# A change to a kernel

A Trainium2 kernel in raw Bass. Each change is traced through the code before it is run; then its result is given, and at the end why.

## The inputs

From the reference program:

~~~python
kernel_name = 'mk_conv_seq_d2_conv_nchw64_d1e6c0'
~~~

The reference program's inputs, by name, type and shape:

~~~text
x: float32 [16, 64, 128, 128]
L0_conv_lpf: float32 [7]
L1_conv_fg_w1: float32 [16, 64]
L1_conv_fg_w2: float32 [64, 16]
L1_conv_q_w: float32 [64, 64]
L1_conv_q_b: float32 [64]
L1_conv_sr1_w: float32 [64, 64, 8, 8]
L1_conv_sr1_b: float32 [64]
L1_conv_ln1_g: float32 [64]
L1_conv_ln1_b: float32 [64]
L1_conv_kv1_w: float32 [64, 128]
L1_conv_kv1_b: float32 [128]
L1_conv_sr2_w: float32 [64, 64, 16, 16]
L1_conv_sr2_b: float32 [64]
L1_conv_ln2_g: float32 [64]
L1_conv_ln2_b: float32 [64]
L1_conv_kv2_w: float32 [64, 128]
L1_conv_kv2_b: float32 [128]
L1_conv_dw_w: float32 [64, 1, 3, 3]
L1_conv_proj_w: float32 [64, 64]
L1_conv_proj_b: float32 [64]
~~~

## The kernel

This version passes the check below. Parts that the changes do not touch are left out, as marked.

~~~python
from contextlib import ExitStack
import numpy as np
import concourse.bass as bass
from concourse import mybir
F32 = mybir.dt.float32
BF16 = mybir.dt.bfloat16
ALU = mybir.AluOpType
ACT = mybir.ActivationFunctionType
AX = mybir.AxisListType
B, C, S = 16, 64, 128
NPIX = S * S
HALF = NPIX // 2
# ... lines 13 to 28 stand in the diff
class Queue:
    def __init__(self, sem):
        self.sem, self.count, self.ops, self.seen = sem, 0, [], {}
    def wait(self, *tokens):
        for t in tokens:
            if t is not None and self.seen.get(t[0], 0) < t[1]:
                self.seen[t[0]] = t[1]
                self.ops.append(lambda e, t=t: e.wait_ge(t[0], t[1]))
    def do(self, fn, *tokens, inc=True):
        self.wait(*tokens)
        if not inc:
            self.ops.append(fn)
            return None
        self.count += 1
        self.ops.append(lambda e: fn(e).then_inc(self.sem, 1))
        return (self.sem, self.count)
    def dma(self, sem, n, out, in_, *tokens):
        self.wait(*tokens)
        self.ops.append(lambda e: e.dma_start(out, in_).then_inc(sem, 16))
        return (sem, 16 * n)
# ... lines 49 to 55 stand in the diff
            return ctx.enter_context(nc.sbuf_tensor(name, shape, dt))
        def sem(name):
            return ctx.enter_context(nc.semaphore(name))
        cst = sb("cst", [128, NSMALL])
        sr1_s = sb("sr1_s", [128, 32, 64])
        sr2_s = sb("sr2_s", [128, 128, 64])
        R1 = sb("R1", [128, 10240])
        R2 = sb("R2", [128, 8448])
        Z = sb("Z", [128, C, S])
        R4 = sb("R4", [128, 8448])
# ... lines 66 to 81 stand in the diff
        MAG = R4[:, 0:66 * C].rearrange("p (k c) -> p k c", c=C)
        GATE = R4[:, 66 * C:132 * C].rearrange("p (k c) -> p k c", c=C)
        MAGT = R2[:, 0:33 * 128]
        HID = R2[0:32, 33 * 128:66 * 128]
        XF = R2[:, 0:S * C].rearrange("p (w c) -> p w c", c=C)
        XFT = R4[:, 0:64 * S].rearrange("p (v h) -> p v h", h=S)
        PB = R1[:, :].rearrange("p (b k n) -> p b k n", b=2, k=10)
        T1 = [W[:, 261 * i:261 * i + 261] for i in range(2)]
        Y = [W[0:CK, 522 + 783 * i:522 + 783 * i + 783].rearrange("p (j n) -> p j n", j=3) for i in range(2)]
        V = [R4[0:CK, 4224 + 1536 * i:5760 + 1536 * i].rearrange("p (i g n) -> p i g n", i=3, g=4) for i in range(2)]
        S1 = [W[:, 512 * i:512 * i + 512].rearrange("p (g k) -> p g k", g=4) for i in range(2)]
        SQR = [W[:, 1024 + 260 * i:1284 + 260 * i].rearrange("p (g k) -> p g k", g=4) for i in range(2)]
        SQI = [W[:, 1544 + 260 * i:1804 + 260 * i].rearrange("p (g k) -> p g k", g=4) for i in range(2)]
        A1 = [W[:, 512 * i:512 * i + 512].rearrange("p (g k) -> p g k", g=4) for i in range(2)]
        A2 = [W[:, 1024 + 512 * i:1536 + 512 * i].rearrange("p (g k) -> p g k", g=4) for i in range(2)]
# ... lines 97 to 190 stand in the diff
                    for j in range(3):
                        p = pe.do(lambda e, j=j, k=k: e.matmul(ps[0:CK, 2 + j, 0:261], lhsT=ut[:, CK * j:CK * j + CK],
                                                               rhs=T1[k], start=True, stop=True), tA[m], fB, inc=j == 2)
                    freeT[k] = p
                    tB[m] = fB = act.do(lambda e, k=k: e.activation(Y[k], ps[0:CK, 2:5, 0:261], ACT.Relu, scale=4.0),
# ... lines 196 to 210 left out
                if 0 <= m < C and m % 4 == 3:
                    gq, vb = m // 4, (m // 4) % 2
                    for i in range(3):
                        p = pe.do(lambda e, i=i, vb=vb: e.matmul(ps[:, 7, :], lhsT=dt[:, i, :],
                                                                 rhs=V[vb][:, i, :, :],
# ... lines 216 to 223 stand in the diff
            freeS, tS, tM = [lB, lB], {}, None
            freeQ = [lB, lB]
            tR, tI = {}, {}
            for n in range(17):
# ... lines 228 to 236 left out
                if m >= 0:
                    k = m % 2
                    pr = ps[:, 2 + k, 0:260].rearrange("p (g k) -> p g k", g=4)
                    pi = ps[:, 4 + k, 0:260].rearrange("p (g k) -> p g k", g=4)
                    pe.do(lambda e, k=k, pr=pr: e.matmul(pr, lhsT=c("cdft"), rhs=S1[k][:, :, 0:65],
                                                         start=True, stop=False), tS[m], fr[k], fi[k], inc=False)
                    p1 = pe.do(lambda e, k=k, pr=pr: e.matmul(pr[:, :, 1:64], lhsT=c("sdft"), rhs=S1[k][:, :, 65:128],
                                                              start=False, stop=True))
                    pe.do(lambda e, k=k, pi=pi: e.matmul(pi, lhsT=c("nsdft"), rhs=S1[k][:, :, 0:65],
                                                         start=True, stop=False), inc=False)
# ... lines 247 to 262 stand in the diff
            for grp in range(9):
                k = grp % 2
                np_ = 4 if grp < 8 else 1
                for i in range(np_):
# ... lines 267 to 301 left out
            tP, tX, tRR = {}, {}, {}
            gt = GATE.rearrange("p k c -> p c k")
            for n in range(18):
                if n < 16:
                    k, s4 = n % 2, slice(4 * n, 4 * n + 4)
# ... lines 307 to 335 left out
            lJ, lI = bJ, bI
            bk = [lT[0], lT[1]]
            tF = []
            pT = []
            for grp in range(16):
# ... lines 341 to 347 left out
                src = ps[:, 6 + k, :].rearrange("p (v h) -> p v h", h=S)
                if k:
                    bk[k] = act.do(lambda e, o=o, src=src: e.activation(o, src, ACT.Copy), p, a2, a4, tX[15])
                else:
                    bk[k] = dve.do(lambda e, o=o, src=src: e.tensor_copy(o, src), p, a2, a4, tX[15])
                tF.append(bk[k])
            lF = bk
            for i in range(8):
                for j in range(4):
# ... lines 357 to 370 stand in the diff
            a = dve.do(lambda e: e.tensor_tensor(XS[:, :], XS[:, :], ps[0:64, 0, 0:320], ALU.subtract), p)
            a = dve.do(lambda e: e.tensor_tensor(XQ[:, :], XS[:, :], XS[:, :], ALU.mult), a)
            p = pe.do(lambda e: e.matmul(ps[0:64, 1, 0:320], lhsT=c("ones64", 64), rhs=XQ[:, :], start=True, stop=True), a)
            a = dve.do(lambda e: e.tensor_scalar(XQ[:, :], ps[0:64, 1, 0:320], 1e-5, None, ALU.add), p)
            a = act.do(lambda e: e.activation(XQ[:, :], XQ[:, :], ACT.Sqrt), a)
# ... lines 376 to 381 left out
            for i, (s0, s1, n, vp, w) in enumerate(segs):
                o, _ = SMALL[f"kv{n}w"]
# ... lines 384 to 394 left out
                o9, _ = SMALL["dw"]
                for tap in range(9):
                    dx, dy = tap // 3, tap % 3
                    sc = cst[0:64, o9 + 3 * dy + dx:o9 + 3 * dy + dx + 1]
                    win = vp[:, dx:dx + w, dy:dy + w]
                    if tap == 0:
                        a = dve.do(lambda e, dst=dst, win=win, sc=sc: e.tensor_scalar(dst, win, sc, None, ALU.mult), a)
                    else:
# ... lines 403 to 417 stand in the diff
            a0 = dve.do(lambda e: e.tensor_copy(VX[:, :, :].rearrange("p a b -> p (a b)"), c("vones")))
            for i in range(2):
                dve.do(lambda e, i=i: e.tensor_copy(
                    VX[:, 4 * i:4 * i + 4, 0:16], ps[:, 2, 64 * i:64 * i + 64].rearrange("p (h d) -> p h d", h=4)), p, a0)
            for r in range(2):
# ... lines 423 to 536 stand in the diff
    def put(name, a, r0=0):
        o, w = SMALL[name]
        sm[r0:r0 + a.shape[0], o:o + a.shape[1]] = a
    n = np.arange(128)
# ... lines 541 to 544 left out
    put("ones64", np.full((64, 64), 1 / 64))
    put("cdft", np.cos(ang) * r)
    put("sdft", np.sin(ang) * r)
    put("nsdft", -np.sin(ang) * r)
# ... lines 549 to 560 stand in the diff
        vo[64 * (h % 2):64 * (h % 2) + 64, 8 + h, 16:32] = 1
    put("vones", vo.reshape(128, 384))
    lp = np.zeros(1024, np.float32)
    lp[512:519] = g["lpf"]
    put("ut", lp[512 + np.arange(261)[None, :] - 2 * n[:, None]])
    rows = np.arange(261)[:, None]
# ... lines 567 to 575 left out
    qw = np.zeros((128, 128), np.float32)
    qw[0:64, 0:64] = g["q_w"]
    qw[64:128, 64:128] = g["q_w"]
    put("qw", qw)
    for name, v in (("qb", g["q_b"]), ("sr1b", g["sr1_b"]), ("sr2b", g["sr2_b"]), ("ln1g", g["ln1_g"]),
                    ("ln1b", g["ln1_b"]), ("ln2g", g["ln2_g"]), ("ln2b", g["ln2_b"]),
                    ("k1b", g["kv1_b"][:64]), ("v1b", g["kv1_b"][64:]), ("k2b", g["kv2_b"][:64]),
                    ("v2b", g["kv2_b"][64:])):
        put(name, v.reshape(64, 1))
# ... lines 585 to 598 stand in the diff
    import concourse.bacc as _bacc
    from concourse.bass_utils import run_bass_kernel_spmd as _run
    nc = _bacc.Bacc("TRN2", target_bir_lowering=False, num_devices=1)
    arrays = host_layout(inputs)
    args = [nc.dram_tensor(k, a.shape, F32, kind="ExternalInput").ap() for k, a in arrays.items()]
    args.append(nc.dram_tensor("out_dram", (B, S, C * S), F32, kind="ExternalOutput").ap())
# ... lines 605 to 607 left out
~~~

## The check

Each version is built for the chip and then run in the instruction-level simulator with its race detector on. The run must end, and the outputs must be finite and agree with the reference within bounds. A version can fail by a data race, a semaphore race, a deadlock, NaN or inf, wrong values, a read of memory that it has not written, or a refusal by the build. The simulator fills memory that was never written with NaN and refuses most reads of bytes that still belong to an earlier tile. The race detector takes semaphore waits and drains, with what follows from them, as order. Queue order serves between TensorE's matmuls and transposes, except in the row-tile case below; on another engine it does not order a compute instruction's write after an earlier compute instruction's read, whatever the distance. It also counts as data races, when nothing orders them, two engines on one PSUM bank and 32-partition quadrant, reads included; two matmuls from different row tiles of one tiling mode into one bank and quadrant; and two Pool instructions in which different Q7 cores both read or both write the same 16 partitions, the cores being counted from each operand's start partition. A wait on an engine's compute instruction covers its earlier compute instructions. Most reads of SBUF or PSUM bytes last written under another tensor's name are refused, padding included.

## Change 1, to the kernel above

~~~diff
--- before.py
+++ after.py
@@ -13,16 +13,17 @@
 RANK = NPIX // 2
 KH = 65
 CK = 87
-STEPS = 28
+STEPS = 26
+DC, AC = 1088, 960
 BIG = 1.0e30
 SMALL = {}
 _off = 0
 for _n, _w in (("ident", 128), ("pair", 128), ("ones64", 64), ("cdft", 128), ("sdft", 128), ("nsdft", 128),
-               ("fdft", 128), ("edft", 128), ("hmask", 4), ("msel", 1280), ("vones", 384),
+               ("fdft", 128), ("edft", 128), ("vones", 384), ("phalf", 128),
                ("ut", 261), ("dt", 384), ("w1", 32), ("w2", 128), ("qw", 128), ("qb", 1),
                ("sr1b", 1), ("sr2b", 1), ("ln1g", 1), ("ln1b", 1), ("ln2g", 1), ("ln2b", 1),
                ("kv1w", 128), ("kv2w", 128), ("k1b", 1), ("v1b", 1), ("k2b", 1), ("v2b", 1),
-               ("dw", 9), ("pw", 64)):
+               ("dw", 9), ("pw", 128)):
     SMALL[_n] = (_off, _w)
     _off += _w
 NSMALL = _off
@@ -49,7 +50,7 @@
     def run(self, e):
         for op in self.ops:
             op(e)
-def program(nc, x, xh, small, sr1w, sr2w, out, nb=B):
+def program(nc, x, lev, msel, xh, small, sr1w, sr2w, out, nb=B):
     ctx = ExitStack()
     with ctx:
         def sb(name, shape, dt=F32):
@@ -66,16 +67,20 @@
         W = sb("Wk", [128, 3072])
         st = sb("st", [128, 64])
         sB = sb("sB", [128, C])
-        dg = sb("dg", [64, C])
-        ones = sb("ones", [128, 128])
+        ones = sb("ones", [64, 128])
         row = sb("row", [1, 128])
+        selk = sb("selk", [64, 3, 4, 96], BF16)
+        KST = sb("KST", [104, 4, 320], BF16)
+        identb = sb("identb", [128, 128], BF16)
         ps = ctx.enter_context(nc.psum_tensor("ps", [128, 8, 512], F32))
         def c(name, rows=128):
             o, w = SMALL[name]
             return cst[0:rows, o:o + w]
         xc = R1[:, 0:HALF]
-        junk = R4[:, 0:HALF // 2].bitcast(BF16)
-        junkf = R4[:, 0:HALF]
+        junk = R4[:, 0:DC // 2].bitcast(BF16)
+        junka = R4[:, 600:600 + AC // 2].bitcast(BF16)
+        tmp = R4[:, 1200:3248]
+        dg = R4[0:64, 3300:3364]
         XH = R2[:, 0:C * S].rearrange("p (c w) -> p c w", c=C)
         RE = R1[:, 0:C * KH].rearrange("p (c k) -> p c k", c=C)
         IM = R1[:, C * KH:2 * C * KH].rearrange("p (c k) -> p c k", c=C)
@@ -97,94 +102,139 @@
         RR = [W[:, 2048 + 512 * i:2560 + 512 * i] for i in range(2)]
         XS, XQ, XN, KK = (R2[0:64, 320 * i:320 * i + 320] for i in range(4))
         VS = R2[0:64, 1280:1664]
-        KST = R2[:, 1664:2944].rearrange("p (b k) -> p b k", b=10)
+        KS = R2[0:64, 1664:2144].bitcast(BF16).rearrange("p (l k) -> p l k", l=3)
         VX = R2[:, 2944:3328].rearrange("p (b k) -> p b k", b=12)
-        VP1 = R2[0:64, 3328:3652].rearrange("p (a b) -> p a b", a=18)
-        VP2 = R2[0:64, 3652:3752].rearrange("p (a b) -> p a b", a=10)
-        Q = [W[:, 512 * i:512 * i + 512] for i in range(2)]
-        ON = [W[:, 1024 + 512 * i:1536 + 512 * i] for i in range(2)]
-        DN = W[:, 2048:2560]
-        MX = [R2[:, 3760 + 16 * i:3776 + 16 * i].rearrange("p (a b) -> p a b", a=4) for i in range(2)]
-        s_c, s_xc, s_xh, s_out = sem("s_c"), sem("s_xc"), sem("s_xh"), sem("s_out")
+        VP1 = R2[0:64, 2144:2468].rearrange("p (a b) -> p a b", a=18)
+        VP2 = R2[0:64, 2468:2568].rearrange("p (a b) -> p a b", a=10)
+        QL = R2[:, 3328:4352].bitcast(BF16)
+        QH = sr1_s[:, 0:16, :].rearrange("p a b -> p (a b)").bitcast(BF16)
+        QM = sr1_s[:, 16:32, :].rearrange("p a b -> p (a b)").bitcast(BF16)
+        QS = [sr2_s[0:104, 64 * i:64 * i + 64, :].rearrange("p a b -> p (a b)").bitcast(BF16)
+              .rearrange("p (h n) -> p h n", h=4) for i in range(2)]
+        QS.append(R2[0:104, 4352:8448].bitcast(BF16).rearrange("p (h n) -> p h n", h=4))
+        MX = [R2[:, 2576 + 16 * i:2592 + 16 * i].rearrange("p (a b) -> p a b", a=4) for i in range(2)]
+        M8 = [R2[:, 2608 + 16 * i:2624 + 16 * i].bitcast(BF16).rearrange("p (a b c) -> p a b c", a=4, c=2)
+              for i in range(2)]
+        RD = [R2[:, 2640 + 16 * i:2656 + 16 * i].rearrange("p (a b) -> p a b", a=4) for i in range(2)]
+        RX = [R2[:, 512 * i:512 * i + 512] for i in range(2)]
+        MR = [W[0:8, 2560 + 256 * i:2816 + 256 * i].bitcast(BF16) for i in range(2)]
+        OR = [W[:, 512 * i:512 * i + 512] for i in range(2)]
+        ON = W[:, 1024:1536]
+        RS = [W[:, 1536 + 512 * i:2048 + 512 * i] for i in range(2)]
+        s_c, s_xc, s_out, s_init = sem("s_c"), sem("s_xc"), sem("s_out"), sem("s_init")
+        s_xh = [sem(f"s_xh{i}") for i in range(8)]
+        s_w1, s_w2 = sem("s_w1"), sem("s_w2")
+        s_qs = [sem(f"s_qs{i}") for i in range(3)]
+        s_m = [sem(f"s_m{i}") for i in range(2)]
         sems = [sem("s_pe"), sem("s_act"), sem("s_dve"), sem("s_pool")]
-        s_init = sem("s_init")
-        with nc.Block() as blk:
-            @blk.sync
-            def _(e):
-                e.dma_start(cst[:, :], small).then_inc(s_c, 16)
-                e.dma_start(sr1_s[:, :, :], sr1w).then_inc(s_c, 16)
-                e.dma_start(sr2_s[:, :, :], sr2w).then_inc(s_c, 16)
-                e.wait_ge(s_c, 48)
-            @blk.vector
-            def _(e):
-                e.memset(ones[:, :], 1.0).then_inc(s_init, 1)
-                e.wait_ge(s_init, 1)
-        pe, act, dve, pool = (Queue(s) for s in sems)
-        sp = Queue(None)
-        def loop(it):
-            xb = x[bass.ds(it, 1), :, :]
-            ob = out[bass.ds(it, 1), :, :]
-            xr = xb.rearrange("a c (t n) -> (a t) c n", t=2)
-            t_xc = None
+        def queues():
+            return [Queue(x) for x in sems] + [Queue(None)]
+        def load_next(sp, it, *after):
+            xr = x[bass.ds(it, 1), :, :].rearrange("a c (t n) -> (a t) c n", t=2)
             for t in range(2):
-                t_xc = sp.dma(s_xc, t + 1, xc[64 * t:64 * t + 64, :], xr[t, :, :])
-            t_xh = sp.dma(s_xh, 1, R2[:, 0:C * S], xh[bass.ds(it, 1), :, :].rearrange("a h n -> (a h) n"))
-            lo, hi, mid, cnt, g, d, mm, tt = (st[:, i:i + 1] for i in range(8))
-            pm = st[:, 8:10]
-            a = dve.do(lambda e: e.tensor_reduce(pm[:, 0:1], xc, axis=AX.X, op=ALU.max), t_xc)
-            b = dve.do(lambda e: e.tensor_reduce(pm[:, 1:2], xc, axis=AX.X, op=ALU.min))
-            sw = pe.do(lambda e: e.matmul(ps[:, 0, 0:2], lhsT=c("pair"), rhs=pm, start=True, stop=True), a, b)
-            a = dve.do(lambda e: e.tensor_tensor(st[:, 10:12], ps[:, 0, 0:2], pm, ALU.subtract), sw)
-            a1 = dve.do(lambda e: e.tensor_tensor(hi, st[:, 10:11], pm[:, 0:1], ALU.max), a)
-            a2 = dve.do(lambda e: e.tensor_tensor(lo, st[:, 11:12], pm[:, 1:2], ALU.min))
-            for _ in range(STEPS):
-                a = dve.do(lambda e: e.tensor_tensor(tt, lo, hi, ALU.add), a1, a2)
-                a = dve.do(lambda e: e.tensor_scalar(mid, tt, 0.5, None, ALU.mult), a)
-                a = dve.do(lambda e: e.tensor_scalar(junk, xc, mid, None, ALU.is_le, ALU.add, accum_out=cnt), a)
-                p = pe.do(lambda e: e.matmul(ps[:, 0, 0:1], lhsT=c("pair"), rhs=cnt, start=True, stop=True), a)
-                a = dve.do(lambda e: e.tensor_scalar(g, ps[:, 0, 0:1], float(RANK), None, ALU.is_ge), p)
-                a = dve.do(lambda e: e.tensor_tensor(d, hi, lo, ALU.subtract))
-                a = dve.do(lambda e: e.tensor_scalar(d, d, 0.5, None, ALU.mult), a)
-                a = dve.do(lambda e: e.tensor_tensor(mm, g, d, ALU.mult), a)
-                a1 = dve.do(lambda e: e.tensor_tensor(hi, hi, mm, ALU.subtract), a)
-                a = dve.do(lambda e: e.tensor_tensor(mm, d, mm, ALU.subtract))
-                a2 = dve.do(lambda e: e.tensor_tensor(lo, lo, mm, ALU.add), a)
-            a = dve.do(lambda e: e.tensor_scalar(junk, xc, hi, None, ALU.is_le, ALU.add, accum_out=cnt), a1, a2)
-            p = pe.do(lambda e: e.matmul(ps[:, 0, 0:1], lhsT=c("pair"), rhs=cnt, start=True, stop=True), a)
-            a = dve.do(lambda e: e.tensor_scalar(g, ps[:, 0, 0:1], float(RANK) + 0.5, None, ALU.is_ge), p)
-            a = dve.do(lambda e: e.tensor_scalar(junkf, xc, hi, BIG, ALU.is_le, ALU.mult))
-            a = dve.do(lambda e: e.tensor_tensor(xc, xc, junkf, ALU.add), a)
-            a = dve.do(lambda e: e.tensor_reduce(pm[:, 0:1], xc, axis=AX.X, op=ALU.min), a)
-            sw = pe.do(lambda e: e.transpose(ps[0:1, 0, 0:128], pm[:, 0:1], c("ident")), a)
-            a = dve.do(lambda e: e.tensor_copy(row[:, :], ps[0:1, 0, 0:128]), sw)
+                tok = sp.dma(s_xc, t + 1, xc[64 * t:64 * t + 64, :], xr[t, :, :], *after)
+            return tok
+        def median(pe, act, dve, pool, t_xc, bank, busy, after):
+            lo, cnt, g, mid, hi = st[:, 0:1], st[:, 1:9], st[:, 9:10], st[:, 10:11], st[:, 11:12]
+            pm, other, hs = st[:, 12:14], st[:, 14:16], st[:, 16:16 + STEPS + 1]
+            mm = st[:, 44:48]
+            P0 = lambda n, rows=128: ps[0:rows, bank, 508:508 + n]
+            for i in range(2):
+                m1 = st[:, 50 + 4 * i:54 + 4 * i]
+                for k in range(4):
+                    a = dve.do(lambda e, i=i, k=k, m1=m1: e.tensor_reduce(m1[:, k:k + 1], xc[:, 2048 * k:2048 * k + 2048],
+                                                                   axis=AX.X, op=(ALU.max, ALU.min)[i]), t_xc)
+                    yield
+                a = dve.do(lambda e, i=i, m1=m1: e.tensor_reduce(pm[:, i:i + 1], m1, axis=AX.X, op=(ALU.max, ALU.min)[i]), a)
+            sw = pe.do(lambda e: e.matmul(P0(2), lhsT=c("pair"), rhs=pm, start=True, stop=True), a, busy())
+            a = dve.do(lambda e: e.tensor_tensor(other, P0(2), pm, ALU.subtract), sw)
+            free = a
+            a1 = dve.do(lambda e: e.tensor_tensor(hi, other[:, 0:1], pm[:, 0:1], ALU.max), a)
+            a2 = dve.do(lambda e: e.tensor_tensor(lo, other[:, 1:2], pm[:, 1:2], ALU.min))
+            a = dve.do(lambda e: e.tensor_tensor(hs[:, 0:1], hi, lo, ALU.subtract), a1, a2)
+            for k in range(STEPS):
+                a = dve.do(lambda e, k=k: e.tensor_scalar(hs[:, k + 1:k + 2], hs[:, k:k + 1], 0.5, None, ALU.mult), a)
+            for k in range(STEPS):
+                b = dve.do(lambda e, k=k: e.tensor_tensor(mid, lo, hs[:, k + 1:k + 2], ALU.add), a, a2)
+                for i in range(4):
+                    o = i * (DC + AC)
+                    a = dve.do(lambda e, i=i, o=o: e.tensor_scalar(junk, xc[:, o:o + DC], mid, None, ALU.is_le, ALU.add,
+                                                                   accum_out=cnt[:, i:i + 1]), b, t_xc, after, free)
+                    s_ = act.do(lambda e, i=i, o=o: e.activation(junka, xc[:, o + DC:o + DC + AC], ACT.Sign, bias=mid,
+                                                                 scale=-1.0, accum_out=cnt[:, 4 + i:5 + i]),
+                                b, t_xc, after, free)
+                    yield
+                for i in range(8):
+                    free = p = pe.do(lambda e, i=i: e.matmul(P0(1), lhsT=c("pair" if i < 4 else "phalf"),
+                                                             rhs=cnt[:, i:i + 1], start=i == 0, stop=i == 7),
+                                     a, s_, busy(), inc=i == 7)
+                a = dve.do(lambda e: e.tensor_scalar(g, P0(1), float(RANK - 4 * AC), None, ALU.is_lt), p)
+                a = dve.do(lambda e, k=k: e.scalar_tensor_tensor(lo, g, hs[:, k + 1:k + 2], lo, ALU.mult, ALU.add), a)
+            b = dve.do(lambda e: e.tensor_tensor(hi, lo, hs[:, STEPS:STEPS + 1], ALU.add), a)
+            for i in range(8):
+                a = dve.do(lambda e, i=i: e.tensor_scalar(junk[:, 0:1024], xc[:, 1024 * i:1024 * i + 1024], hi, None,
+                                                          ALU.is_le, ALU.add, accum_out=cnt[:, i:i + 1]), b, free)
+                yield
+            for i in range(8):
+                free = p = pe.do(lambda e, i=i: e.matmul(P0(1), lhsT=c("pair"), rhs=cnt[:, i:i + 1], start=i == 0,
+                                                         stop=i == 7), a, busy(), inc=i == 7)
+            a = dve.do(lambda e: e.tensor_scalar(g, P0(1), float(RANK) + 0.5, None, ALU.is_ge), p)
+            a = None
+            for i in range(4):
+                xs = xc[:, 2048 * i:2048 * i + 2048]
+                a = dve.do(lambda e, xs=xs: e.tensor_scalar(tmp, xs, hi, BIG, ALU.is_le, ALU.mult), b, a)
+                a = pool.do(lambda e, xs=xs: e.tensor_tensor(tmp, tmp, xs, ALU.add), a)
+                yield
+                yield
+                a = dve.do(lambda e, i=i: e.tensor_reduce(mm[:, i:i + 1], tmp, axis=AX.X, op=ALU.min), a)
+                yield
+            a = dve.do(lambda e: e.tensor_reduce(pm[:, 0:1], mm, axis=AX.X, op=ALU.min), a)
+            sw = pe.do(lambda e: e.transpose(ps[0:1, bank, 384:512], pm[:, 0:1], c("ident")), a, busy())
+            a = dve.do(lambda e: e.tensor_copy(row[:, :], ps[0:1, bank, 384:512]), sw)
             a = dve.do(lambda e: e.tensor_tensor(row[:, 0:64], row[:, 0:64], row[:, 64:128], ALU.min), a)
-            sw = pe.do(lambda e: e.matmul(ps[0:64, 0, 0:1], lhsT=row[0:1, 0:64], rhs=ones[0:1, 0:1],
-                                          start=True, stop=True), a)
-            v2, q = st[0:64, 12:13], st[0:64, 13:14]
-            a = dve.do(lambda e: e.tensor_tensor(v2, ps[0:64, 0, 0:1], hi[0:64], ALU.subtract), sw)
-            a = dve.do(lambda e: e.tensor_scalar(g[0:64], g[0:64], -0.5, 0.5, ALU.mult, ALU.add))
+            yield
+            sw = pe.do(lambda e: e.matmul(P0(1, 64), lhsT=row[0:1, 0:64], rhs=ones[0:1, 0:1], start=True, stop=True),
+                       a, busy())
+            v2, q = st[0:64, 48:49], st[0:64, 49:50]
+            a = dve.do(lambda e: e.tensor_tensor(v2, P0(1, 64), hi[0:64], ALU.subtract), sw)
+            a = dve.do(lambda e: e.tensor_scalar(g[0:64], g[0:64], -0.5, 0.5, ALU.mult, ALU.add), a)
             a = dve.do(lambda e: e.tensor_tensor(v2, v2, g[0:64], ALU.mult), a)
             a = dve.do(lambda e: e.tensor_tensor(q, v2, hi[0:64], ALU.add), a)
             a = dve.do(lambda e: e.tensor_scalar(q, q, -1.0, 0.0, ALU.mult, ALU.max), a)
-            a = dve.do(lambda e: e.tensor_scalar(dg[:, :], c("ident", 64)[:, 0:64], q, None, ALU.mult), a)
-            p = pe.do(lambda e: e.matmul(ps[:, 0, 0:64], lhsT=ones[0:64, :], rhs=dg[:, :], start=True, stop=True), a)
-            t_sb = dve.do(lambda e: e.tensor_copy(sB[:, :], ps[:, 0, 0:64]), p)
+            a = dve.do(lambda e: e.tensor_scalar(dg, c("ident", 64)[:, 0:64], q, None, ALU.mult), a)
+            yield
+            p = pe.do(lambda e: e.matmul(ps[:, bank, 448:512], lhsT=ones[:, :], rhs=dg, start=True, stop=True), a, busy())
+            done.append(dve.do(lambda e: e.tensor_copy(sB[:, :], ps[:, bank, 448:512]), p))
+        done = []
+        def loop(it):
+            ob = out[bass.ds(it, 1), :, :]
+            xr = xh[bass.ds(it, 1), :, :].rearrange("a h n -> (a h) n")
+            t_xh = [sp.dma(s_xh[k], 1, R2[:, 1024 * k:1024 * k + 1024], xr[:, 1024 * k:1024 * k + 1024]) for k in range(8)]
+            t_xc = load_next(sp, it)
+            t_w1 = sp.dma(s_w1, 1, sr1_s[:, :, :], sr1w)
+            t_w2 = sp.dma(s_w2, 1, sr2_s[:, :, :], sr2w)
             add = []
             for k in range(8):
                 add.append(pool.do(lambda e, k=k: e.tensor_tensor(
                     XH[:, 8 * k:8 * k + 8, :], XH[:, 8 * k:8 * k + 8, :],
-                    sB[:, 8 * k:8 * k + 8].unsqueeze(2).to_broadcast([128, 8, 128]), ALU.add), t_sb, t_xh))
+                    sB[:, 8 * k:8 * k + 8].unsqueeze(2).to_broadcast([128, 8, 128]), ALU.add), t_xh[k]))
+            t_sb = None
             ut, dt = c("ut"), c("dt", CK).rearrange("p (j n) -> p j n", j=3)
             fA = [t_sb, None]
             fB, fC, fD = None, [None, None], None
             tA, tB, tC, tZ = {}, {}, {}, {}
-            freeT, freeY, freeV = [None, None], [None, None], [t_sb, t_sb]
+            freeT, freeY, freeV = [None, None], [None, None], [None, None]
+            done.clear()
+            med = median(pe, act, dve, pool, t_xc, 1, lambda: fA[1], add[7])
             for n in range(C + 4):
+                if n > 0:
+                    for _ in range(2):
+                        next(med, None)
                 if n < C:
-                    k = n % 2
+                    k = 0
                     p = pe.do(lambda e, n=n, k=k: e.matmul(ps[:, k, 0:261], lhsT=XH[:, n, :], rhs=ut,
                                                            start=True, stop=True), add[n // 8], fA[k])
-                    tA[n] = fA[k] = dve.do(lambda e, k=k: e.tensor_copy(T1[k], ps[:, k, 0:261]), p, freeT[k])
+                    tA[n] = fA[0] = dve.do(lambda e, n=n: e.tensor_copy(T1[n % 2], ps[:, 0, 0:261]), p, freeT[n % 2])
                 m = n - 1
                 if 0 <= m < C:
                     k = m % 2
@@ -216,8 +266,10 @@
                                                                  start=i == 0, stop=i == 2), tC[m], fD, inc=i == 2)
                     freeV[vb] = p
                     tZ[gq] = fD = dve.do(lambda e, gq=gq: e.tensor_copy(
-                        Z[:, 4 * gq:4 * gq + 4, :], ps[:, 7, :].rearrange("p (g w) -> p g w", g=4)), p)
-            lA, lB, lC, lD = fA, fB, fC, fD
+                        Z[:, 4 * gq:4 * gq + 4, :], ps[:, 7, :].rearrange("p (g w) -> p g w", g=4)), p, (s_out, 16))
+            for _ in med:
+                pass
+            lA, lB, lC, lD = [fA[0], done[0]], fB, fC, fD
             f1 = [lA[0], lA[1]]
             fr = [lB, lB]
             fi = [lB, lC[0]]
@@ -247,16 +299,16 @@
                     p2 = pe.do(lambda e, k=k, pi=pi: e.matmul(pi[:, :, 1:64], lhsT=c("cdft"), rhs=S1[k][:, :, 65:128],
                                                               start=False, stop=True))
                     freeS[k] = p2
-                    act.do(lambda e, m=m, pr=pr: e.activation(RE[:, 4 * m:4 * m + 4, :], pr, ACT.Copy), p1, t_sb)
+                    act.do(lambda e, m=m, pr=pr: e.activation(RE[:, 4 * m:4 * m + 4, :], pr, ACT.Copy), p1, done[0])
                     a = fr[k] = act.do(lambda e, k=k, pr=pr: e.activation(SQR[k], pr, ACT.Square), freeQ[k])
                     tR[m] = a
-                    b = fi[k] = dve.do(lambda e, m=m, pi=pi: e.tensor_copy(IM[:, 4 * m:4 * m + 4, :], pi), p2)
+                    b = fi[k] = dve.do(lambda e, m=m, pi=pi: e.tensor_copy(IM[:, 4 * m:4 * m + 4, :], pi), p2, done[0])
                     tI[m] = b
                     q1 = pool.do(lambda e, m=m, k=k: e.tensor_tensor(SQI[k], IM[:, 4 * m:4 * m + 4, :],
                                                                      IM[:, 4 * m:4 * m + 4, :], ALU.mult), b, lB, freeQ[k])
                     tM = freeQ[k] = pool.do(lambda e, m=m, k=k: e.tensor_tensor(
-                        MAG[:, 0:65, 4 * m:4 * m + 4].rearrange("p k g -> p g k"), SQR[k], SQI[k], ALU.add), q1, a)
-            mz = dve.do(lambda e: e.memset(MAG[:, 65:66, :], 0.0), t_sb)
+                        MAG[:, 0:65, 4 * m:4 * m + 4].rearrange("p k g -> p g k"), SQR[k], SQI[k], ALU.add), q1, a, done[0])
+            mz = dve.do(lambda e: e.memset(MAG[:, 65:66, :], 0.0), done[0])
             tq = act.do(lambda e: e.activation(MAG[:, 0:65, :], MAG[:, 0:65, :], ACT.Sqrt), tM)
             bk = [lC[1], lD]
             tT = []
@@ -357,14 +409,14 @@
                     p1 = pe.do(lambda e, i=i, j=j: e.matmul(
                         ps[0:64, 0, 0:256].rearrange("p (a b) -> p a b", a=16), lhsT=sr1_s[:, 4 * i + j, :],
                         rhs=XFT[:, j::4, i::8], start=i + j == 0, stop=i + j == 10),
-                        *lF, lI[0], inc=i + j == 10)
+                        *lF, lI[0], t_w1, inc=i + j == 10)
             for i in range(16):
                 for j in range(8):
                     p2 = pe.do(lambda e, i=i, j=j: e.matmul(
                         ps[0:64, 1, 0:64].rearrange("p (a b) -> p a b", a=8), lhsT=sr2_s[:, 8 * i + j, :],
                         rhs=XFT[:, j::8, i::16], start=i + j == 0, stop=i + j == 22),
-                        lI[1], inc=i + j == 22)
-            vz = dve.do(lambda e: e.memset(R2[0:64, 3328:3752], 0.0), *lF)
+                        lI[1], t_w2, inc=i + j == 22)
+            vz = dve.do(lambda e: e.memset(R2[0:64, 2144:2568], 0.0), *lF)
             a = dve.do(lambda e: e.tensor_scalar(XS[:, 0:256], ps[0:64, 0, 0:256], c("sr1b", 64), None, ALU.add), p1)
             a = dve.do(lambda e: e.tensor_scalar(XS[:, 256:320], ps[0:64, 1, 0:64], c("sr2b", 64), None, ALU.add), p2)
             p = pe.do(lambda e: e.matmul(ps[0:64, 0, 0:320], lhsT=c("ones64", 64), rhs=XS[:, :], start=True, stop=True), a)
@@ -403,15 +455,18 @@
                         a = dve.do(lambda e, dst=dst, win=win, sc=sc: e.scalar_tensor_tensor(
                             dst, win, sc, dst, ALU.mult, ALU.add), a)
             av = dve.do(lambda e: e.tensor_copy(VS[:, 320:384], VS[:, 256:320]), a)
-            a = dve.do(lambda e: e.tensor_copy(KST[:, :, :].rearrange("p a b -> p (a b)"), c("msel")))
-            a0 = a
+            a = dve.do(lambda e: e.tensor_copy(KS[:, 0, :], KK), av)
+            a1 = dve.do(lambda e: e.tensor_tensor(XQ, KK, KS[:, 0, :], ALU.subtract), a)
+            a = dve.do(lambda e: e.tensor_copy(KS[:, 1, :], XQ), a1)
+            a = dve.do(lambda e: e.tensor_tensor(KS[:, 2, :], XQ, KS[:, 1, :], ALU.subtract), a)
+            fK = [p1, p2]
+            fK = [(dve.sem, dve.count)] * 2
             for h in range(4):
-                o, _ = SMALL["hmask"]
-                msk = cst[0:64, o + h:o + h + 1]
-                dve.do(lambda e, h=h, msk=msk: e.tensor_scalar(KST[0:64, 2 * h:2 * h + 2, :].rearrange("p a b -> p (a b)"),
-                                                               KK[:, 0:256], msk, None, ALU.mult), a0)
-                tK = dve.do(lambda e, h=h, msk=msk: e.tensor_scalar(
-                    KST[0:64, 8 + h // 2, 64 * (h % 2):64 * (h % 2) + 64], KK[:, 256:320], msk, None, ALU.mult))
+                for l in range(3):
+                    p = pe.do(lambda e, h=h, l=l: e.matmul(ps[0:96, h % 2, 0:320], lhsT=selk[:, l, h, :],
+                                                           rhs=KS[:, l, :], start=l == 0, stop=l == 2),
+                              a, fK[h % 2], inc=l == 2)
+                tK = fK[h % 2] = act.do(lambda e, h=h: e.activation(KST[0:96, h, :], ps[0:96, h % 2, 0:320], ACT.Copy), p)
             for i in range(3):
                 p = pe.do(lambda e, i=i: e.transpose(ps[:, 2, 64 * i:64 * i + 64], VS[:, 128 * i:128 * i + 128],
                                                      c("ident", 64)[:, 0:64]), av, lJ[0], inc=i == 2)
@@ -423,114 +478,204 @@
                 tV = dve.do(lambda e, r=r: e.tensor_copy(
                     VX[64 * r:64 * r + 64, 8 + r:12:2, 0:16],
                     ps[64 * r:64 * r + 64, 2, 128:192].rearrange("p (h d) -> p h d", h=4)[:, r::2, :]))
-            qz = None
-            for k in range(2):
-                qz = pool.do(lambda e, k=k: e.memset(Q[k][64:128, :], 0.0), tX[15], p1)
-            qz2 = qz
-            NT = 32
-            bS = [tV, tK]
-            bS = [(dve.sem, dve.count), (dve.sem, dve.count)]
+            NU = 8
+            bS = [tK, (dve.sem, dve.count)]
             bM = [(dve.sem, dve.count), (dve.sem, dve.count)]
-            b6 = lF[0]
-            b7 = lF[1]
-            tQ, tN, tO, tE = {}, {}, {}, {}
-            freeQt, freeP, freeO = [qz2, qz2], [None, None], [None, None]
+            b6, b7 = lF[0], lF[1]
+            tL, tN, tE, tQm, tU, tMD, tR1 = {}, {}, {}, {}, {}, {}, {}
+            freeU, freeP, freeOR, freeRS, freeMX, freeM8, freeON, freeRD = {}, [None] * 2, [None] * 2, [None] * 2, \
+                [None] * 2, [None] * 2, None, [None] * 2
             oo, _ = SMALL["qw"]
-            kb = lambda b: KST[:, b, :]
-            hk = lambda h: (KST[:, 2 * h:2 * h + 2, :].rearrange("p a b -> p (a b)"),
-                            KST[:, 8 + h // 2, 64 * (h % 2):64 * (h % 2) + 64])
-            def project_q(t):
+            def stage(g, j):
                 nonlocal b6
-                k, v0, par = t % 2, 4 * (t // 2), t % 2
-                p = pe.do(lambda e: e.matmul(ps[0:64, 6, :], lhsT=cst[:, oo + 64 * par:oo + 64 * par + 64],
-                                             rhs=XFT[:, v0:v0 + 4, :], start=True, stop=True), b6, tF[15], tF[14])
-                tQ[t] = b6 = act.do(lambda e: e.activation(Q[k][0:64, :], ps[0:64, 6, :], ACT.Identity,
-                                                           bias=c("qb", 64)), p, freeQt[k])
-            def maxima(t, i):
+                v0, o = 16 * g + 4 * j, 512 * j
+                p = pe.do(lambda e: e.matmul(ps[:, 6, :], lhsT=c("qw"), rhs=XFT[:, v0:v0 + 4, :], start=True, stop=True),
+                          b6, lF[0], lF[1])
+                gone = [tL[u][0] for u in (2 * g - 2, 2 * g - 1) if u >= 0]
+                a = act.do(lambda e: e.activation(QH[:, o:o + 512], ps[:, 6, :], ACT.Identity, bias=c("qb")),
+                           p, p1, *gone)
+                r = RS[j % 2]
+                a = b6 = dve.do(lambda e: e.scalar_tensor_tensor(r, ps[:, 6, :], c("qb"), QH[:, o:o + 512],
+                                                                 ALU.add, ALU.subtract), a, freeRS[j % 2])
+                a = pool.do(lambda e: e.tensor_copy(QM[:, o:o + 512], r), a, *gone)
+                freeRS[j % 2] = pool.do(lambda e: e.tensor_tensor(QL[:, o:o + 512], r, QM[:, o:o + 512], ALU.subtract), a)
+                tQm[g] = freeRS[j % 2]
+            def load_unit(u):
+                g, par, k = u // 2, u % 2, u % 3
+                n = 24 * (u // 3)
+                for r, part in enumerate((QH, QH, QH, QM, QM, QL)):
+                    for h in range(4):
+                        n += 1
+                        r0 = 64 * par + 16 * h
+                        t_ = sp.dma(s_qs[k], n, QS[k][16 * r:16 * r + 16, h, :], part[r0:r0 + 16, :],
+                                    tQm[g], freeU.get(u - 3), t_w2, p2)
+                tL[u] = (t_,)
+            def maxima(u, s4, i):
+                t = 4 * u + s4
                 k, h, blk_, bq = t % 2, i % 4, i // 4, i % 2
-                q = Q[k][0:64, 128 * blk_:128 * blk_ + 128]
-                k1, k2 = hk(h)
-                pe.do(lambda e: e.matmul(ps[:, 4 + bq, 0:256], lhsT=q, rhs=k1[0:64], start=True, stop=True),
-                      tQ[t], bM[bq], inc=False)
-                p = pe.do(lambda e: e.matmul(ps[:, 4 + bq, 256:320], lhsT=q, rhs=k2[0:64], start=True, stop=True))
+                q = QS[u % 3][0:96, h, 512 * s4 + 128 * blk_:512 * s4 + 128 * blk_ + 128]
+                p = pe.do(lambda e: e.matmul(ps[:, 4 + bq, 0:320], lhsT=q, rhs=KST[0:96, h, :], start=True, stop=True),
+                          tL[u][0], tK, bM[bq])
                 bM[bq] = dve.do(lambda e: e.tensor_reduce(MX[k][:, blk_, h:h + 1], ps[:, 4 + bq, 0:320],
-                                                          axis=AX.X, op=ALU.max), p, tN.get(t - 2))
-            def lay_max(t):
+                                                          axis=AX.X, op=ALU.max), p)
+            def lay_max(u, s4):
+                nonlocal b6
+                t = 4 * u + s4
+                k = t % 2
+                a = dve.do(lambda e: e.tensor_copy(M8[k][:, :, :, 0], MX[k]), *bM, freeM8[k])
+                a = dve.do(lambda e: e.tensor_tensor(M8[k][:, :, :, 1], MX[k], M8[k][:, :, :, 0], ALU.subtract), a)
+                pb = ps[:, 6, 0:256].bitcast(BF16)
+                for i in range(4):
+                    p = pe.do(lambda e, i=i: e.transpose(pb[0:8, 128 * i:128 * i + 128],
+                                                         M8[k][:, i, :, :].rearrange("p a b -> p (a b)"), identb[:, :]),
+                              a, b6, inc=i == 3)
+                freeM8[k] = p
+                a = b6 = act.do(lambda e: e.activation(MR[k], pb[0:8, :], ACT.Copy), p, tN.get(t - 2))
+                n = 4 * (t // 2)
+                for h in range(4):
+                    n += 1
+                    tN[t] = sp.dma(s_m[k], n, QS[u % 3][96:104, h, 512 * s4:512 * s4 + 512], MR[k], a, freeU.get(u - 3))
+            def scores(t, w):
+                u, s4, k, g2 = t // 4, t % 4, t % 2, w % 2
+                for i in range(2):
+                    b_ = 2 * w + i
+                    if b_ < 8:
+                        h, c0 = b_ // 2, 128 * (b_ % 2)
+                        p = pe.do(lambda e, h=h, c0=c0, i=i: e.matmul(
+                            ps[:, 2 * g2 + i, :], lhsT=KST[:, h, c0:c0 + 128],
+                            rhs=QS[u % 3][:, h, 512 * s4:512 * s4 + 512], start=True, stop=True),
+                            tN[t], tL[u][0], bS[g2], inc=i == 1)
+                    else:
+                        for r in range(2):
+                            h = 2 * (b_ - 8) + r
+                            p = pe.do(lambda e, h=h, r=r, i=i: e.matmul(
+                                ps[64 * r:64 * r + 64, 2 * g2 + i, :], lhsT=KST[:, h, 256:320],
+                                rhs=QS[u % 3][:, h, 512 * s4:512 * s4 + 512], start=True, stop=True),
+                                bS[g2], inc=i == 1 and r == 1)
+                if w == 4:
+                    freeU[u] = p
+                tE[t] = bS[g2] = act.do(lambda e: e.activation(PB[:, k, 2 * w:2 * w + 2, :], ps[:, 2 * g2:2 * g2 + 2, :],
+                                                               ACT.Exp), p, freeP[k], done[0])
+            def weigh(t, i):
+                nonlocal b7
+                k = t % 2
+                for h in range(4):
+                    src = 2 * h + i if i < 2 else 8 + h // 2
+                    p = pe.do(lambda e, h=h, src=src: e.matmul(
+                        ps[32 * h:32 * h + 32, 7, :], lhsT=VX[:, 4 * i + h, :], rhs=PB[:, k, src, :],
+                        start=i == 0, stop=i == 2), tE[t], b7, tV, inc=i == 2 and h == 3)
+                if i == 2:
+                    freeP[k] = p
+                    tU[t] = b7 = act.do(lambda e: e.activation(OR[k], ps[:, 7, :], ACT.Copy), p, freeOR[k])
+            def denominators(t):
                 nonlocal b6
                 k = t % 2
                 for i in range(4):
-                    p = pe.do(lambda e, i=i: e.transpose(ps[0:4, 6, 128 * i:128 * i + 128], MX[k][:, i, :], c("ident")),
-                              bM[0], bM[1], b6, inc=i == 3)
-                tN[t] = b6 = dve.do(lambda e: e.tensor_copy(Q[k][64:68, :], ps[0:4, 6, :]), p)
-            def scores(t, u):
-                k, g2 = t % 2, u % 2
-                for i in range(2):
-                    p = pe.do(lambda e, i=i: e.matmul(ps[:, 2 * g2 + i, :], lhsT=kb(2 * u + i), rhs=Q[k],
-                                                      start=True, stop=True), tN[t], tQ[t], bS[g2], inc=i == 1)
-                if u == 4:
-                    freeQt[k] = p
-                tE[t] = bS[g2] = act.do(lambda e: e.activation(PB[:, k, 2 * u:2 * u + 2, :], ps[:, 2 * g2:2 * g2 + 2, :],
-                                                               ACT.Exp), p, freeP[k])
-            def weigh(t):
-                nonlocal b7
+                    p = pe.do(lambda e, i=i: e.transpose(ps[:, 6, 128 * i:128 * i + 128], OR[k][:, 128 * i:128 * i + 128],
+                                                         c("ident")), tU[t], b6, inc=i == 3)
+                b6 = dve.do(lambda e: e.reciprocal(
+                    RD[k], ps[:, 6, :].rearrange("p (a h d) -> p a h d", a=4, h=4)[:, :, :, 16]), p, tR1.get(t - 2))
+                tR1[t] = pool.do(lambda e: e.tensor_copy(
+                    RX[k].rearrange("p (a h d) -> p a h d", a=4, h=4), RD[k].unsqueeze(3).to_broadcast([128, 4, 4, 32])),
+                    b6, freeRD[k], tK)
+            def normalise(t):
+                nonlocal b6
                 k = t % 2
-                for i in range(3):
-                    for h in range(4):
-                        src = 2 * h + i if i < 2 else 8 + h // 2
-                        p = pe.do(lambda e, i=i, h=h, src=src: e.matmul(
-                            ps[32 * h:32 * h + 32, 7, :], lhsT=VX[:, 4 * i + h, :], rhs=PB[:, k, src, :],
-                            start=i == 0, stop=i == 2), tE[t], b7, inc=i == 2 and h == 3)
-                freeP[k] = p
-                a = dve.do(lambda e: e.stream_shuffle(DN, ps[:, 7, :], [16 + j % 16 for j in range(32)]), p)
-                a = dve.do(lambda e: e.reciprocal(DN, DN), a)
-                tO[t] = b7 = dve.do(lambda e: e.tensor_tensor(ON[k], ps[:, 7, :], DN, ALU.mult), a, freeO[k])
+                for i in range(4):
+                    p = pe.do(lambda e, i=i: e.matmul(
+                        ps[:, 6, 128 * i:128 * i + 128], lhsT=RX[k][:, 128 * i:128 * i + 128],
+                        rhs=c("ident"), start=True, stop=True), tR1[t], b6, inc=i == 3)
+                freeRD[k] = p
+                freeOR[k] = tMD[t] = b6 = dve.do(lambda e: e.tensor_tensor(ON, OR[k], ps[:, 6, :], ALU.mult), p, freeON)
             def project_out(t):
-                nonlocal b6
-                k, v0, par = t % 2, 4 * (t // 2), t % 2
+                nonlocal b6, freeON
+                u, s4 = t // 4, t % 4
+                w0 = 2 * (16 * (u // 2) + 4 * s4) + u % 2
                 for i in range(4):
-                    p = pe.do(lambda e, i=i: e.matmul(ps[:, 6, 64 * i:64 * i + 64], lhsT=ON[k][:, 128 * i:128 * i + 128],
-                                                      rhs=c("pw"), start=True, stop=True), tO[t], b6, inc=i == 3)
-                freeO[k] = p
-                zz = Z[:, :, 2 * v0 + par:2 * v0 + par + 7:2].rearrange("p c w -> p w c")
-                b6 = dve.do(lambda e: e.tensor_tensor(zz, ps[:, 6, 0:256].rearrange("p (w c) -> p w c", w=4), zz,
-                                                      ALU.add), p)
+                    p = pe.do(lambda e, i=i: e.matmul(ps[:, 6, 128 * i:128 * i + 128], lhsT=ON[:, 128 * i:128 * i + 128],
+                                                      rhs=c("pw"), start=True, stop=True), tMD[t], b6, inc=i == 3)
+                freeON = p
+                zz = Z[:, :, w0:w0 + 7:2].rearrange("p c w -> p w c")
+                b6 = dve.do(lambda e: e.tensor_tensor(
+                    zz, ps[:, 6, :].rearrange("p (w c) -> p w c", w=4)[:, :, 0:64], zz, ALU.add), p)
                 return b6
-            pe.wait(bS[0])
-            project_q(0)
-            for i in range(16):
-                maxima(0, i)
-            lay_max(0)
+            for j in range(4):
+                stage(0, j)
+            load_unit(0)
+            load_unit(1)
+            for s4 in range(4):
+                for i in range(16):
+                    maxima(0, s4, i)
+                lay_max(0, s4)
+            for j in range(4):
+                stage(1, j)
             last = None
+            NT = 4 * NU
             for t in range(NT + 1):
-                if t + 1 < NT:
-                    project_q(t + 1)
+                u, s4 = t // 4, t % 4
+                nu = u + 1
+                if t < NT and s4 == 0 and u + 2 < NU:
+                    load_unit(u + 2)
+                todo = [lambda i=i: maxima(nu, s4, i) for i in range(16)] if nu < NU else []
+                def some(n):
+                    for _ in range(min(n, len(todo))):
+                        todo.pop(0)()
+                for w in range(5):
+                    if t < NT:
+                        scores(t, w)
+                    some(2)
+                    if t >= 1:
+                        if w < 3:
+                            weigh(t - 1, w)
+                        if w == 3:
+                            denominators(t - 1)
+                    some(1)
+                if t < NT and u % 2 == 1 and s4 >= 2 and (u + 3) // 2 < 4:
+                    for j in (2 * (s4 - 2), 2 * (s4 - 2) + 1):
+                        stage((u + 3) // 2, j)
+                some(16)
                 if t >= 1:
-                    weigh(t - 1)
-                nmax = 0
-                for u in range(5):
-                    if t < NT:
-                        scores(t, u)
-                    for _ in range((3, 3, 3, 3, 4)[u]):
-                        if t + 1 < NT:
-                            maxima(t + 1, nmax)
-                            nmax += 1
-                if t + 1 < NT:
-                    lay_max(t + 1)
-                if t >= 1:
+                    normalise(t - 1)
                     last = project_out(t - 1)
-            t_o = sp.dma(s_out, 1, ob.rearrange("a h n -> (a h) n"), Z[:, :, :].rearrange("p c w -> p (c w)"), last)
-            sp.wait(t_o)
-        with nc.Fori(0, nb) as it:
-            loop(it)
+                if nu < NU and t < NT:
+                    lay_max(nu, s4)
+            sp.wait(last)
+            sp.ops.append(lambda e: e.sem_clear(s_out))
+            sp.ops.append(lambda e: e.dma_start(ob.rearrange("a h n -> (a h) n"),
+                                                Z[:, :, :].rearrange("p c w -> p (c w)")).then_inc(s_out, 16))
+        def finish():
             with nc.Block() as blk:
                 blk.sync(lambda e: sp.run(e))
                 blk.gpsimd(lambda e: pool.run(e))
                 blk.scalar(lambda e: act.run(e))
                 blk.vector(lambda e: dve.run(e))
                 blk.tensor(lambda e: pe.run(e))
-            for s in sems + [s_xc, s_xh, s_out]:
-                nc.sync.sem_clear(s)
+        def clear(*more):
+            for q in sems + s_xh + s_qs + s_m + [s_xc, s_w1, s_w2, *more]:
+                nc.sync.sem_clear(q)
             nc.all_engine_barrier()
+        pe, act, dve, pool, sp = queues()
+        t_c = sp.dma(s_c, 1, cst[:, :], small)
+        t_l = sp.dma(s_w1, 1, R2[0:64, 0:1152], lev)
+        t_l2 = sp.dma(s_w2, 1, R2[96:104, 2000:3280], msel)
+        t_xc = load_next(sp, B - 1)
+        dve.do(lambda e: e.tensor_copy(selk[:, :, :, :].rearrange("p a b c -> p (a b c)"), R2[0:64, 0:1152]), t_l)
+        dve.do(lambda e: e.tensor_copy(KST[96:104, :, :].rearrange("p a b -> p (a b)"), R2[96:104, 2000:3280]), t_l2)
+        dve.do(lambda e: e.tensor_copy(identb[:, :], c("ident")), t_c)
+        o1 = dve.do(lambda e: e.memset(ones[:, :], 1.0))
+        dve.ops.append(lambda e: e.memset(st[:, 60:61], 0.0).then_inc(s_out, 16))
+        pe.wait(t_c, o1)
+        done.clear()
+        for _ in median(pe, act, dve, pool, t_xc, 1, lambda: None, None):
+            pass
+        finish()
+        clear(s_c)
+        with nc.Fori(0, nb) as it:
+            pe, act, dve, pool, sp = queues()
+            loop(it)
+            finish()
+            clear()
+        nc.sync.wait_ge(s_out, 16)
 def host_layout(inp):
     g = {k[8:] if k.startswith("L") else k: np.asarray(v) for k, v in inp.items()}
     sm = np.zeros((128, NSMALL), np.float32)
@@ -549,12 +694,7 @@
     put("fdft", np.concatenate([np.cos(ang[:, 0:65]), -np.sin(ang[:, 1:64])], 1) * r)
     wt = np.where((n[:65] == 0) | (n[:65] == 64), 1.0, 2.0)
     put("edft", np.concatenate([np.cos(ang[0:65, :]) * wt[:, None], -2 * np.sin(ang[1:64, :])], 0) * r)
-    put("hmask", (n[:64, None] // 16 == np.arange(4)[None, :]) * 1.0)
-    ms = np.zeros((128, 10, 128))
-    for h in range(4):
-        ms[64 + h, 2 * h:2 * h + 2, :] = -1
-        ms[64 + h, 8 + h // 2, 64 * (h % 2):64 * (h % 2) + 64] = -1
-    put("msel", ms.reshape(128, 1280))
+    put("phalf", (n[:, None] % 64 == n[None, :] % 64) * 0.5)
     vo = np.zeros((128, 12, 32))
     vo[:, 0:8, 16:32] = 1
     for h in range(4):
@@ -585,14 +725,22 @@
     put("kv1w", g["kv1_w"])
     put("kv2w", g["kv2_w"])
     put("dw", g["dw_w"].reshape(64, 9))
-    pw = np.zeros((128, 64), np.float32)
+    pw = np.zeros((128, 128), np.float32)
     for h in range(4):
-        pw[32 * h:32 * h + 16] = g["proj_w"][16 * h:16 * h + 16]
-    pw[16] = g["proj_b"]
+        pw[32 * h:32 * h + 16, 0:64] = g["proj_w"][16 * h:16 * h + 16]
+    pw[16, 0:64] = g["proj_b"]
     put("pw", pw)
     def taps(w, k):
         return np.ascontiguousarray(w.reshape(64, 64, k, k // 2, 2).transpose(4, 1, 2, 3, 0).reshape(128, k * k // 2, 64))
-    return {"x_in": g["x"].reshape(B, C, NPIX),
+    lev = np.zeros((64, 3, 4, 96), np.float32)
+    for h in range(4):
+        for r, p in enumerate((0, 1, 2, 0, 1, 0)):
+            lev[16 * h + np.arange(16), p, h, 16 * r + np.arange(16)] = 1
+    msel = np.zeros((8, 4, 320), np.float32)
+    for h in range(4):
+        msel[2 * h:2 * h + 2, h] = -1
+    return {"xn_in": np.roll(g["x"].reshape(B, C, NPIX), -1, 0), "lev_in": lev.reshape(64, 1152),
+            "msel_in": msel.reshape(8, 1280),
             "xh_in": np.ascontiguousarray(g["x"].transpose(0, 2, 1, 3)).reshape(B, S, C * S), "small_in": sm, "sr1_in": taps(g["sr1_w"], 8),
             "sr2_in": taps(g["sr2_w"], 16)}
 def kernel(**inputs):
~~~

### Trace

1. The hunks in order.
- Constants: `STEPS = 26`, `DC, AC = 1088, 960`; `SMALL` loses `hmask` and `msel`, gains `phalf`, and `pw` widens to 128.
- Signature: new inputs `lev`, `msel`.
- Tensors: bf16 `selk`, `KST`, `identb`; `ones` shrinks to 64 rows; `junk`, `junka`, `tmp`, `dg` are views of `R4`.
- Views and semaphores: `KS`, `QL`, `QH`, `QM`, `QS`, `MX`, `M8`, `RD`, `RX`, `MR`, `OR`, `ON`, `RS`; `s_xh[8]`, `s_w1`, `s_w2`, `s_qs[3]`, `s_m[2]`. The median becomes a generator on PSUM bank 1, interleaved with the conv loop, whose stage A now uses bank 0 only.
- The `Z` copy waits on `(s_out, 16)`; `done[0]` replaces `t_sb`.
- The `sr1`/`sr2` matmuls wait on `t_w1`, `t_w2`.
- `KST` is built by matmuls from `selk` and `KS`.
- Attention is rewritten with DMA staging into `QS`; the output store is deferred; a prologue block is added.
- Host: `phalf`, `pw`, `lev`, `msel`, rolled `x`.

2. SBUF. Printed fp32 columns: `sr1_s` 2048, `sr2_s` 8192, `R1` 10240, `R2` 8448, `Z` 8192, `R4` 8448, `W` 3072, `st` 64, `sB` 64, `ones` 128, `row` 128, giving 49024. `NSMALL`: 128+128+64+640+384+128+261+384+32+128+128+11+256+9+128 = 2809. That is 51833 × 4 = 207332 bytes, plus `selk` 2304, `KST` 2560 and `identb` 256: 212452. The Trainium skill, "SBUF — State Buffer", leaves about 208 KiB = 212992 bytes after the descriptor scratch. It fits with a few hundred bytes to spare. The old layout was 2809 − 128 − 64 + 1284 = 3901 small columns plus `dg` 64, 52989 × 4 = 211956, so the growth is 496 bytes. Alignment padding is not printed.

3. Prologue, operands. `t_l` fills `R2[0:64, 0:1152]` and `t_l2` fills `R2[96:104, 2000:3280]`; widths 3·4·96 = 1152 and 4·320 = 1280 match their copies. Each copy waits on its token. `dve.ops.append(... memset(st[:, 60:61], 0.0).then_inc(s_out, 16))` is a compute increment of 16. The overview of the Trainium skill, "Trainium Kernel Development and Optimization", gives 1 for compute semaphores; whether the builder enforces this is not printed, so a refusal stays open.

4. Columns of `st`: `lo` 0, `cnt` 1:9, `g` 9, `mid` 10, `hi` 11, `pm` 12:14, `other` 14:16, `hs` 16:43, `mm` 44:48, `v2`/`q` 48:50, `m1` 50:58, memset 60. No overlap. The `xc` slices cover 4 × 2048 = 8192 = `HALF`.

5. The count. Where no x equals `mid`, ACT accumulates Sign(mid − x) = le − gt = 2·le − AC per slice. `phalf` halves the sum over two partitions and four slices: le − 8·AC/2 = le − 4·AC. The threshold `RANK - 4 * AC` agrees.

6. Does anything order the writes to `junk`? In step k = 0, `b` writes `mid`. Then i = 0..3 each run `tensor_scalar(junk, ...)` with tokens `b, t_xc, after, free`. `Queue.wait` emits a wait only when `seen` is lower, so i = 0 waits on `b` and i = 1, 2, 3 carry no wait. All four write bytes 0:2176 of every `R4` partition row. The four ACT `Sign` instructions write `junka` the same way. These are same-engine write-after-write pairs with queue order only. The check grants queue order between TensorE instructions and names write-after-read as unordered elsewhere; it does not state the write-after-write case. The old loop had one `junk` write per step, chained by `a`. This is a new, unguarded pattern in the prologue, and its status depends on the detector.

7. Write after read in the bisection. `mid` of step k+1 waits on `a`, the `lo` update, which follows `g`, `p`, and the PE wait on `a, s_`; `s_` covers all four ACT reads of `mid`. `cnt` writes wait on `free`, the previous PE group. `P0(1)` is rewritten after the count `a`, which waited on `b`, which waited on the `lo` update after the read into `g`. `tmp`: the first write waits on `b` only, later ones on the previous reduce. All closed by those tokens.

8. `g[0:64]` is rewritten after `v2`, and `pm[:, 0:1]` after long chains: closed. The final matmul into `ps[:, 1, 448:512]` follows the `dg` chain, which follows the read of `P0(1, 64)`.

9. In the loop, `sB` is read by the Pool adds and rewritten by the median. `after = add[7]` is waited on by the DVE count, so the later copy is ordered. `xc` and `R2` loads follow the all-engine barrier. Bank 1 belongs to the median alone until `f1[1] = done[0]`. `V` starts at `R4` column 4224, above `dg` at 3364.

10. `s_out`. Trip 0: the value is 16 from the prologue; DVE waits `>= 16` before the first `Z` copy. SP later waits on `last`, a DVE token after that wait, then runs `sem_clear(s_out)` and issues the store. The clear is ordered after the DVE wait. Trip 1: DVE waits for the store's 16, after the barrier. Is the clear in trip 1 ordered after the store's increments? Through the DVE wait and `last`, yes.

11. `s_qs`. Unit 0 issues 24 DMAs with increments to 384; `tL` is the full count. Unit 3 reuses `s_qs[0]` with n 25..48 after `freeU[0]`. `load_unit(u + 2)` at t = 4 loads unit 3, and `freeU[0]` was set at t = 3, w = 4: defined. `stage(2)` runs at t = 6, 7 and unit 4 loads at t = 8. `gone` makes ACT and Pool wait on the full counts of the prior two units.

12. `s_m[k]`. `lay_max(0, 0)` counts to 64, and `lay_max(0, 2)` to 128 on the same semaphore. Its ACT copy waits on `tN[0]` = 64 before the DMAs are issued, so 64 is met unambiguously first. Closed by `tN.get(t - 2)`.

13. `MX[k]` write after read. `lay_max(0, 0)` reads `MX[0]` in the subtract. `maxima(0, 2, 0)` rewrites it, waiting on `p`. In between, `lay_max(0, 1)` waits on `*bM`, later DVE tokens, which cover that subtract. Closed.

14. `QS[2]` lies in `R2[.., 4352:8448]` and `QL` in 3328:4352, over the old `XF`. Writers descend from `lF`, which follows the transposes reading `XF`. `QS[0]`, `QS[1]` overwrite `sr2_s` after `p2`. `p2` is the last token with `inc`, at `i + j == 22`, only (15, 7). `QH` waits on `p1`; `QM` follows through `a`.

15. `RX[k]` overwrites `R2[:, 0:1024]` (`XS`, `XQ`, `XN`, part of `KK`) after `tK` and `b6`: ordered. `RD[k]` waits on `tR1[t - 2]`. `OR`, `ON` and `RS` overwrite `W`, whose last earlier readers are in lines left out.

16. Bank conflicts. In `stage`, DVE reads bank 6 after the ACT token `a`. `maxima` alternates banks 4, 5 under `bM`. Bank 2 first waits on `bS[0] = tK`, an ACT token, while DVE's `VX` copies read bank 2 up to `tV`. Is `scores(0, 0)` ordered after `tV`? `stage(0, 0)`'s DVE instruction is later than `tV`, and PE waits on it as `b6`. Closed. The row tile of `pb[0:8]` transposes and of 96- and 104-row matmuls starts at partition 0 throughout.

17. Weighing. The semaphore protocol, banks and reuse chains traced close on printed tokens. Open points by order met: a build refusal for space (a few hundred bytes of margin) or for the compute increment of 16; then the unguarded `junk` and `junka` write-after-write, present on every schedule and first met at k = 0, i = 1 of the prologue. By the check's wording only waits and drains order non-TensorE accesses, and no line closes this pair, so a data race is the forecast, with a pass the main alternative.

Verdict before the run: it fails with a data race (chance of passing: 36 in 100).

### Result

The version failed with a data race.

~~~text
RaceCondition: Single-core race (core 0)
WRITE(R4) without proper synchronization with prior op WRITE(R4) which is DVE instruction #47, but this WRITE is only synchronized with DVE instructions through #46.
Prior Instruction I-311 : DVE TensorScalarPtr wait:S[s_dve]>=45 out=[dt.bfloat16@R4_set:[[16896, 128], [1, 1088]], dt.float32@st_set+1:[[64, 128], [1, 1]]] in=[dt.float32@R1_set:[[10240, 128], [1, 1088]], dt.float32@st_set+10:[[64, 128], [1, 1]]] op0=AluOpType.is_le reverse0=False op1=AluOpType.add reverse1=False apply_transpose=False is_tensor_scalar_addr=False is_scalar_tensor_tensor=False is_tensor_tensor_scan=False negate_second_output=False  update:S[s_dve]++1
Current Instruction I-312 : DVE TensorScalarPtr out=[dt.bfloat16@R4_set:[[16896, 128], [1, 1088]], dt.float32@st_set+2:[[64, 128], [1, 1]]] in=[dt.float32@R1_set+2048:[[10240, 128], [1, 1088]], dt.float32@st_set+10:[[64, 128], [1, 1]]] op0=AluOpType.is_le reverse0=False op1=AluOpType.add reverse1=False apply_transpose=False is_tensor_scalar_addr=False is_scalar_tensor_tensor=False is_tensor_tensor_scan=False negate_second_output=False  update:S[s_dve]++1
~~~

## Trying a fix

Step 6 found it: DVE #47 (I-311, i = 0) and I-312 (i = 1) both write `junk` in `R4`, ordered only through #46. The eight final counts into `junk[:, 0:1024]` and the `Sign` writes to `junka` repeat the slip; each needs its predecessor's token.

~~~diff
--- before.py
+++ after.py
@@ -159,4 +159,7 @@
                 for i in range(4):
                     o = i * (DC + AC)
+                    if i:
+                        dve.wait(a)
+                        act.wait(s_)
                     a = dve.do(lambda e, i=i, o=o: e.tensor_scalar(junk, xc[:, o:o + DC], mid, None, ALU.is_le, ALU.add,
                                                                    accum_out=cnt[:, i:i + 1]), b, t_xc, after, free)
@@ -173,4 +176,5 @@
             b = dve.do(lambda e: e.tensor_tensor(hi, lo, hs[:, STEPS:STEPS + 1], ALU.add), a)
             for i in range(8):
+                dve.wait(a)
                 a = dve.do(lambda e, i=i: e.tensor_scalar(junk[:, 0:1024], xc[:, 1024 * i:1024 * i + 1024], hi, None,
                                                           ALU.is_le, ALU.add, accum_out=cnt[:, i:i + 1]), b, free)
~~~

Each write to `junk` or `junka` now follows the completed write before it, and the step boundaries were already closed by `b`. The waits name earlier instructions of the same queue, so they add no cycle, and no byte or count changes. The first race stopped the run in the prologue, so a second fault in the attention part or in left-out lines may still show; the traced chains there close, which favours a pass. Chance of passing: 72 in 100.

The patched version gave wrong values.

~~~text
output 0 (16, 64, 128, 128): relative error 2.292e-01 (under 2e-2 is asked for); farthest at (10, 8, 54, 59): -10.681559562683105 for 7.323967933654785
~~~

### A second try, on top of the first

The first try's cure held: the `R4` race is gone, and wrong values that it hid now show. The relative error is 2.292e-01 against 2e-2, farthest at column 59, an odd one. The old `project_q` put each parity of columns on partitions 0 to 63 and added `c("qb", 64)`. The new `stage` projects both at once with `c("qw")`: parity 1 lands on partitions 64 to 127, and both its ACT and DVE instructions add `c("qb")` over 128 rows. The host's `put(name, v.reshape(64, 1))` fills rows 0 to 63 only; `sm` starts as zeros, so odd columns get queries without bias, unless a left-out line fills them. `project_out` sends odd units to odd columns. The bias has to stand in both halves, as `qw` does.

~~~diff
--- before.py
+++ after.py
@@ -722,4 +722,5 @@
     qw[64:128, 64:128] = g["q_w"]
     put("qw", qw)
+    put("qb", g["q_b"].reshape(64, 1), 64)
     for name, v in (("qb", g["q_b"]), ("sr1b", g["sr1_b"]), ("sr2b", g["sr2_b"]), ("ln1g", g["ln1_g"]),
                     ("ln1b", g["ln1_b"]), ("ln2g", g["ln2_g"]), ("ln2b", g["ln2_b"]),
~~~

Rows 64 to 127 of `qb` now hold the same 64 values as rows 0 to 63, so `QH` and the remainder in `stage` get the bias for both parities. Neither the width of `SMALL` nor any instruction changes, so no new race or space risk arises. The check's values do not show that `q_b` is nonzero; if it is zero, another fault remains. The odd column and the otherwise consistent score split and normalisation favour a pass. Chance of passing: 77 in 100.

The patched version passed the check.

Both runs together confirm the patch: the first removed the race, and the `qb` line alone then turned wrong values into a pass, so `q_b` is nonzero and no left-out line had filled rows 64 to 127. It cures both faults, though it was not run on a chip. The waits for `junka` and for the eight final counts were not tested alone.

## Why change 1 failed

The message and the check's wording together give the first rule: two DVE writes to the same bytes must be ordered by a semaphore wait or a drain, or by what follows from one, and queue order does not serve.

The second rule is that a `[P, 1]` constant must be filled on every partition of its instruction. The earlier kernel kept to 64 rows with `c("qb", 64)`.

To the race only the checker objects: the printed code never reads `junk` or `junka`, and each count goes to its own `cnt` column.

The trace in hindsight. Step 6 decided it, and step 17 named the exact pair, k = 0, i = 1. Step 16 is false in "Bank 2 first waits on `bS[0] = tK`": `scores(0, 0)` writes banks 0 and 1; among the scores, bank 2 is first written by `scores(0, 1)`, under `bS[1]`, the DVE count at `tV`. The build accepted both the 212452 bytes and the compute increment of 16.

The first run's message says nothing of the `junka` writes; the patched version chains them with `act.wait(s_)`. The trace missed the eight unchained `junk[:, 0:1024]` writes, also mended. It missed the half-filled `qb` column too, which the race hid and the second run showed as wrong values. Step 15 left the earlier readers of `W` to left-out lines.

To carry over. When one `accum_out` instruction is split into several that share a throwaway output tile on an engine other than TensorE, check that each write is ordered after the previous one, by a wait on its token or on one that follows it, or by a drain. A token-caching helper such as `Queue.wait` emits no wait for tokens already seen, and the race detector rejects the unordered writes even if the tile is never read. When an instruction is widened from 64 to 128 partitions, check that the host fills its per-partition constants on all 128 rows.
